# A change to a kernel

A Trainium2 kernel in Tile for eight cores. Each change is traced through the code before it is run; then its result is given, and at the end why.

## The inputs

From the reference program:

~~~python
kernel_name = 'mk_macaron_d1_jaxref_r8_d34b66'
~~~

The reference program's inputs, by name, type and shape, before any split over the cores:

~~~text
L0_attn_hidden_states: bfloat16 [1, 2048, 512]
L0_attn_Wq: bfloat16 [4096, 512]
L0_attn_Wk: bfloat16 [1024, 512]
L0_attn_Wv: bfloat16 [1024, 512]
L0_attn_Wo: bfloat16 [512, 4096]
L0_attn_Wg: bfloat16 [4096, 512]
L0_attn_Win: bfloat16 [32, 512]
L0_attn_dt_bias: bfloat16 [32]
L0_attn_A_log_bias: bfloat16 [32]
L0_attn_gnorm_w: bfloat16 [128]
L0_ffn_router_weight: bfloat16 [64, 512]
L0_ffn_router_bias: bfloat16 [64]
L0_ffn_expert_bias: bfloat16 [64, 512]
~~~

## The kernel

This version passes the check below.

~~~python
import numpy as np
import ml_dtypes
import concourse.bass as bass
import concourse.tile as tile
from concourse import mybir
BF = mybir.dt.bfloat16
F32 = mybir.dt.float32
ACT = mybir.ActivationFunctionType
ALU = mybir.AluOpType
PSUM = bass.MemoryType.PSUM
DRAM = bass.MemoryType.DRAM
GROUPS = [list(range(8))]
CORES = ("core_a", "core_b", "hbm")
P = 128
HID = 512
L = 2048
NCH = 16
NH = 4
def input_shard_spec():
    return {
        "L0_attn_Wq": (CORES, None),
        "L0_attn_Wk": (CORES, None),
        "L0_attn_Wv": (CORES, None),
        "L0_attn_Wg": (CORES, None),
        "L0_attn_Win": (CORES, None),
        "L0_attn_dt_bias": (CORES,),
        "L0_attn_A_log_bias": (CORES,),
        "L0_attn_Wo": (None, CORES),
    }
def _tables():
    inv = 1.0 / 10000.0 ** (np.arange(0, P, 2, dtype=np.float32) / P)
    ang = np.arange(L, dtype=np.float32)[None, :] * inv.astype(np.float32)[:, None]
    cos = np.concatenate([np.cos(ang), np.cos(ang)], 0)
    sin = np.concatenate([-np.sin(ang), np.sin(ang)], 0)
    idx = np.arange(P)
    b16 = lambda a: np.ascontiguousarray(a.astype(ml_dtypes.bfloat16))
    sel = np.zeros((P, 8, P), np.float32)
    for n in range(8):
        for s in range(8):
            for t in range(16):
                sel[s * 16 + t, n, n * 16 + t] = 1.0
    return dict(
        cs=b16(np.stack([cos, sin], 1)),
        ident=b16(np.eye(P)),
        ident32=np.eye(P, dtype=np.float32),
        ones=b16(np.full((P, P), 1.0 / P)),
        sel=b16(sel),
        tri=(idx[:, None] <= idx[None, :]).astype(np.float32),
        one32=np.ones((P, P), np.float32),
        mask=np.where(idx[None, :] >= idx[:, None], 0.0, -1e30).astype(np.float32),
    )
def kernel(tc: tile.TileContext, ins: dict, outs: list) -> None:
    from contextlib import ExitStack
    nc = tc.nc
    out = outs[0]
    x_d = ins["L0_attn_hidden_states"]
    with ExitStack() as es:
        const = es.enter_context(tc.tile_pool(name="const", bufs=1))
        big = es.enter_context(tc.tile_pool(name="big", bufs=1))
        work = es.enter_context(tc.tile_pool(name="work", bufs=2))
        small = es.enter_context(tc.tile_pool(name="small", bufs=4))
        psum = es.enter_context(tc.tile_pool(name="psum", bufs=1, space=PSUM))
        dram = es.enter_context(tc.tile_pool(name="dram", bufs=1, space=DRAM))
        def pst(tag, bufs, shape=(P, 512), dt=F32):
            return psum.tile(list(shape), dt, name="ps_" + tag, tag=tag, bufs=bufs)
        pid = nc.sync.partition_id()
        xv = x_d.rearrange("o (a n r t) h -> (o r) a n t h", a=2, n=8, r=8, t=16)
        xb = []
        for a in range(2):
            t = big.tile([P, HID], BF, name=f"xb{a}")
            nc.sync.dma_start(
                out=t[:],
                in_=xv[bass.ds(pid, 1), a].rearrange("o n t h -> (o n) t h"),
            )
            xb.append(t)
        tab = _tables()
        def load_const(name, dt):
            arr = tab[name]
            d = nc.inline_tensor(arr, name=f"c_{name}")
            t = const.tile(list(arr.shape), dt, name=name)
            nc.scalar.dma_start(out=t[:], in_=d[:])
            return t
        ident = load_const("ident", BF)
        rw = const.tile([64, HID], BF, name="rw")
        nc.sync.dma_start(out=rw[:], in_=ins["L0_ffn_router_weight"][:, :])
        eb = const.tile([64, HID], BF, name="eb")
        nc.sync.dma_start(out=eb[:], in_=ins["L0_ffn_expert_bias"][:, :])
        rb = const.tile([1, 64], BF, name="rb")
        nc.sync.dma_start(out=rb[:], in_=ins["L0_ffn_router_bias"][:].unsqueeze(0))
        onesrow = const.tile([1, P], BF, name="onesrow")
        nc.vector.memset(onesrow[:], 1.0)
        eps = const.tile([P, 1], F32, name="eps")
        nc.vector.memset(eps[:], 1e-5)
        def load_w(key, rows):
            nt = rows // P
            tag = {"Wq": "ktok", "Wg": "vtok"}.get(key, "raw_" + key)
            t = big.tile([P, nt, HID], BF, name="raw_" + key, tag=tag)
            nc.sync.dma_start(
                out=t[:], in_=ins["L0_attn_" + key].rearrange("(a p) h -> p a h", p=P)
            )
            return t
        win = const.tile([NH, HID], BF, name="raw_Win")
        nc.sync.dma_start(out=win[:], in_=ins["L0_attn_Win"][:, :])
        wv = load_w("Wv", 128)
        wk = load_w("Wk", 128)
        wg = load_w("Wg", 512)
        wq = load_w("Wq", 512)
        wo = load_w("Wo", 512)
        dtb = const.tile([P, NH], BF, name="dtb")
        nc.sync.dma_start(out=dtb[:], in_=ins["L0_attn_dt_bias"][:].partition_broadcast(P))
        alog = const.tile([P, NH], BF, name="alog")
        nc.sync.dma_start(
            out=alog[:], in_=ins["L0_attn_A_log_bias"][:].partition_broadcast(P)
        )
        gw = const.tile([P, 1], BF, name="gw")
        nc.sync.dma_start(out=gw[:], in_=ins["L0_attn_gnorm_w"][:].unsqueeze(1))
        tri = load_const("tri", F32)
        one32 = load_const("one32", F32)
        ident32 = load_const("ident32", F32)
        mask = load_const("mask", F32)
        ones = load_const("ones", BF)
        cs_t = load_const("cs", BF)
        sel = load_const("sel", BF)
        rwT = const.tile([P, 4, 64], BF, name="rwT")
        pt = pst("proj", 2, (P, 4, 64), BF)
        for kt in range(4):
            nc.tensor.transpose(pt[:, kt, :], rw[:, kt * P : (kt + 1) * P], ident[:64, :64])
        nc.vector.tensor_copy(rwT[:], pt[:])
        def ln_stats(src, nm):
            st = small.tile([P, 6], F32, name="st", tag="st")
            nc.vector.bn_stats(st[:], src)
            mv = small.tile([P, 2], F32, name="mv", tag="mv")
            nc.vector.bn_aggr(mv[:], st[:])
            rs = small.tile([P, 1], F32, name="rs", tag="rs")
            nc.scalar.activation(rs[:], mv[:, 1:2], ACT.Ln, bias=eps[:])
            nc.scalar.activation(rs[:], rs[:], ACT.Exp, scale=-0.5)
            return mv, rs
        def normed_T(src, mv, rs, dst):
            h = work.tile([P, HID], BF, name="h", tag="h")
            nc.vector.tensor_scalar(
                h[:], src, mv[:, 0:1], rs[:], op0=ALU.subtract, op1=ALU.mult
            )
            p = pst("proj", 2, (P, 4, P), BF)
            for kt in range(4):
                nc.tensor.transpose(p[:, kt, :], h[:, kt * P : (kt + 1) * P], ident[:])
            nc.vector.tensor_copy(dst, p[:])
        def ffn(src, dst):
            mv, rs = ln_stats(src, "f")
            hT = work.tile([P, 4, P], BF, name="hT", tag="hT")
            normed_T(src, mv, rs, hT[:])
            pl = pst("proj", 2, (P, 64))
            for kt in range(4):
                nc.tensor.matmul(pl[:], hT[:, kt, :], rwT[:, kt, :], start=kt == 0, stop=False)
            nc.tensor.matmul(pl[:], onesrow[:], rb[:], start=False, stop=True)
            m8 = small.tile([P, 8], F32, name="m8", tag="m8")
            nc.vector.max(m8[:], pl[:])
            nm = small.tile([P, 1], F32, name="nm", tag="nm")
            nc.vector.tensor_scalar(nm[:], m8[:, 0:1], -1.0, None, op0=ALU.mult)
            ex = small.tile([P, 64], F32, name="ex", tag="ex")
            z = small.tile([P, 1], F32, name="z", tag="z")
            nc.scalar.activation(ex[:], pl[:], ACT.Exp, bias=nm[:], accum_out=z[:])
            w = small.tile([P, 64], BF, name="w", tag="w")
            ws = small.tile([P, 1], F32, name="ws", tag="ws")
            nc.vector.scalar_tensor_tensor(
                w[:], pl[:], m8[:, 7:8], ex[:], op0=ALU.is_ge, op1=ALU.mult, accum_out=ws[:]
            )
            pw = pst("proj", 2, (64, P), BF)
            nc.tensor.transpose(pw[:], w[:], ident[:])
            wT = small.tile([64, P], BF, name="wT", tag="wT")
            nc.scalar.copy(wT[:], pw[:])
            pm = pst("proj", 2)
            nc.tensor.matmul(pm[:], wT[:], eb[:], start=True, stop=True)
            s2 = small.tile([P, 1], F32, name="s2", tag="s2")
            nc.vector.tensor_scalar(z[:], z[:], 2.0, None, op0=ALU.mult)
            nc.vector.reciprocal(s2[:], z[:])
            u = small.tile([P, 1], F32, name="u", tag="u")
            nc.vector.scalar_tensor_tensor(
                u[:], ws[:], s2[:], rs[:], op0=ALU.mult, op1=ALU.mult
            )
            c = small.tile([P, 1], F32, name="c", tag="c")
            nc.vector.tensor_scalar(c[:], mv[:, 0:1], u[:], -1.0, op0=ALU.mult, op1=ALU.mult)
            nc.vector.tensor_scalar(u[:], u[:], 1.0, None, op0=ALU.add)
            t = work.tile([P, HID], F32, name="t", tag="fft", bufs=1)
            nc.vector.tensor_scalar(t[:], src, u[:], c[:], op0=ALU.mult, op1=ALU.add)
            nc.vector.scalar_tensor_tensor(
                dst, pm[:], s2[:], t[:], op0=ALU.mult, op1=ALU.add
            )
        def exchange(dst, src, pattern, repeat):
            with tc.collective(replica_groups=GROUPS, shared_outs=[dst], sems=1) as cc:
                (recv,) = cc.sems
                kw = dict(repeat=pattern) if repeat else dict(rearrange=pattern)
                inc = cc.remote_dma_broadcast_einops(dst, src, remote_sem=recv, **kw)
                cc.wait_inc(recv, inc, acquire=[dst])
        x1 = []
        every = []
        for a in range(2):
            t = big.tile([P, HID], F32, name=f"x1_{a}")
            ffn(xb[a][:], t[:])
            x1.append(t)
            mv, rs = ln_stats(t[:], "n")
            hn = work.tile([P, 4, P], BF, name="hn", tag="hn")
            normed_T(t[:], mv, rs, hn[:])
            ev = big.tile([P, 8, 4, P], BF, name=f"ev{a}", tag=f"ev{a}")
            exchange(ev[:], hn[:], "R p k f -> S p R k f", True)
            hc = big.tile([P, 4, 8, P], BF, name=f"hc{a}")
            for kt in range(4):
                nc.vector.tensor_copy(
                    hc[:, kt].rearrange("p n (r t) -> p n r t", r=8),
                    ev[:, :, kt, :].rearrange("p r (n t) -> p n r t", n=8),
                )
            every.append(hc)
        def wT4(dst, srcs, scale=None):
            p = pst("proj", 2, (P, 4, P), BF)
            for i, s in enumerate(srcs):
                nc.tensor.transpose(p[:, i, :], s, ident[:])
            if scale is None:
                nc.scalar.copy(dst, p[:])
            else:
                nc.vector.tensor_scalar(dst, p[:], scale, None, op0=ALU.mult)
        sl = lambda i: slice(i * P, (i + 1) * P)
        wvT = const.tile([P, 4, 132], BF, name="wvT")
        wT4(wvT[:, :, 0:P], [wv[:, 0, sl(k)] for k in range(4)])
        pw_ = pst("proj", 2, (P, 4, NH), BF)
        for kt in range(4):
            nc.tensor.transpose(pw_[:, kt, :], win[:, sl(kt)], ident[:NH, :NH])
        nc.vector.tensor_copy(wvT[:, :, P : P + NH], pw_[:])
        wkT = const.tile([P, 4, P], BF, name="wkT")
        wT4(wkT[:], [wk[:, 0, sl(k)] for k in range(4)])
        wgT = const.tile([P, NH, 4, P], BF, name="wgT")
        wqT = const.tile([P, NH, 4, P], BF, name="wqT")
        woT = const.tile([P, NH, HID], BF, name="woT")
        for h in range(NH):
            wT4(wgT[:, h], [wg[:, h, sl(k)] for k in range(4)])
        for h in range(NH):
            wT4(wqT[:, h], [wq[:, h, sl(k)] for k in range(4)])
        gw32 = const.tile([P, 1], F32, name="gw32")
        nc.vector.tensor_copy(gw32[:], gw[:])
        for h in range(NH):
            wT4(
                woT[:, h, :].rearrange("p (a b) -> p a b", a=4),
                [wo[:, k, sl(h)] for k in range(4)],
                gw32[:],
            )
        nA = const.tile([P, NH], F32, name="nA")
        nc.scalar.activation(nA[:], alog[:], ACT.Exp)
        nc.vector.tensor_scalar(nA[:], nA[:], -1.0, None, op0=ALU.mult)
        gate, qT, qe, vw, dec = {}, {}, {}, {}, {}
        ktok = big.tile([P, NCH, P], BF, name="ktok", tag="ktok")
        vtok = big.tile([P, NCH, P], BF, name="vtok", tag="vtok")
        bcol = big.tile([P, NCH, NH], F32, name="bcol")
        cdec = big.tile([P, NCH, NH], F32, name="cdec")
        wcol = big.tile([P, NCH, NH], F32, name="wcol")
        def grp(g, kt):
            n0 = (g % 2) * 4
            return every[g // 2][:, kt, n0 : n0 + 4, :]
        def v_dt(half):
            ev = every[half]
            zt = small.tile([P, 8, NH], F32, name="zt", tag="zt", bufs=2)
            for n2 in range(4):
                p = pst("proj", 2, (P, 2, 256))
                for j in range(2):
                    n = n2 * 2 + j
                    for kt in range(4):
                        nc.tensor.matmul(
                            p[:, j, 0:132],
                            ev[:, kt, n, :],
                            wvT[:, kt, :],
                            start=kt == 0,
                            stop=kt == 3,
                        )
                c0 = half * 8 + n2 * 2
                nc.scalar.copy(vtok[:, c0 : c0 + 2, :], p[:, :, 0:P])
                nc.vector.tensor_tensor(
                    zt[:, n2 * 2 : n2 * 2 + 2, :],
                    p[:, :, P : P + NH],
                    dtb[:].unsqueeze(1).broadcast_to([P, 2, NH]),
                    op=ALU.add,
                )
            s32 = lambda nm: small.tile([P, 8, NH], F32, name=nm, tag=nm, bufs=2)
            na = s32("na")
            nc.vector.scalar_tensor_tensor(
                na[:], zt[:], -1.0, zt[:], op0=ALU.mult, op1=ALU.min
            )
            nc.scalar.activation(na[:], na[:], ACT.Exp)
            nc.scalar.activation(na[:], na[:], ACT.Ln, bias=1.0)
            dt = s32("dt")
            nc.vector.scalar_tensor_tensor(
                dt[:], zt[:], 0.0, na[:], op0=ALU.max, op1=ALU.add
            )
            g = s32("g")
            nc.vector.tensor_tensor(
                g[:], dt[:], nA[:].unsqueeze(1).broadcast_to([P, 8, NH]), op=ALU.mult
            )
            pg = pst("proj", 2, (P, 2, 32))
            gf = g[:].rearrange("p a b -> p (a b)")
            nc.tensor.matmul(pg[:, 0, :], tri[:], gf, start=True, stop=True)
            nc.tensor.matmul(pg[:, 1, :], one32[:], gf, start=True, stop=True)
            G = s32("G")
            Gf = G[:].rearrange("p a b -> p (a b)")
            nc.vector.tensor_copy(Gf, pg[:, 0, :])
            hs = slice(half * 8, half * 8 + 8)
            nc.scalar.activation(
                cdec[:, hs, :].rearrange("p a b -> p (a b)"), pg[:, 1, :], ACT.Exp
            )
            nc.vector.tensor_scalar(dt[:], dt[:], 1e-18, None, op0=ALU.max)
            nc.scalar.activation(dt[:], dt[:], ACT.Ln)
            nc.vector.tensor_tensor(bcol[:, hs, :], dt[:], G[:], op=ALU.subtract)
            wl = s32("wl")
            nc.vector.tensor_tensor(
                wl[:].rearrange("p a b -> p (a b)"),
                pg[:, 1, :],
                bcol[:, hs, :].rearrange("p a b -> p (a b)"),
                op=ALU.add,
            )
            nc.scalar.activation(wcol[:, hs, :], wl[:], ACT.Exp)
            pr = pst("proj", 2, (32, P))
            nc.tensor.transpose(pr[:], Gf, ident32[:])
            grow = small.tile([32, P], F32, name="grow", tag="grow", bufs=2)
            nc.vector.tensor_copy(grow[:], pr[:])
            erow = small.tile([32, P], BF, name="erow", tag="erow", bufs=2)
            nc.scalar.activation(erow[:], pr[:], ACT.Exp)
            gd = dram.tile([32, P], F32, name=f"gd{half}")
            ed = dram.tile([32, P], BF, name=f"ed{half}")
            nc.sync.dma_start(out=gd[:], in_=grow[:])
            nc.sync.dma_start(out=ed[:], in_=erow[:])
            return gd, ed
        def bcast(c, gd, ed):
            rs = slice((c % 8) * 4, (c % 8) * 4 + 8)
            Gb = work.tile([P, 8 * P], F32, name="Gb", tag="Gb")
            eGb = work.tile([P, 8 * P], BF, name="eGb", tag="eGb")
            nc.sync.dma_start(
                out=Gb[:], in_=gd[rs, :].rearrange("a b -> (a b)").partition_broadcast(P)
            )
            nc.sync.dma_start(
                out=eGb[:], in_=ed[rs, :].rearrange("a b -> (a b)").partition_broadcast(P)
            )
            v = lambda t: t[:].rearrange("p (n h i) -> p n h i", n=2, h=NH)
            return v(Gb), v(eGb)
        def gates(g):
            gate[g] = big.tile([P, NH, 512], BF, name="gate", tag="gate", bufs=3)
            for h in range(NH):
                p = pst("proj", 2)
                for kt in range(4):
                    nc.tensor.matmul(
                        p[:], wgT[:, h, kt, :], grp(g, kt), start=kt == 0, stop=kt == 3
                    )
                nc.scalar.activation(
                    gate[g][:, h, :], p[:], ACT.Silu
                )
        def qk(g):
            raw = work.tile([P, NH + 1, 512], BF, name="raw", tag="raw")
            sw = work.tile([P, NH + 1, 512], BF, name="sw", tag="sw", bufs=1)
            for h in (4, 0, 1, 2, 3):
                p = pst("proj", 2)
                for kt in range(4):
                    w = wkT[:, kt, :] if h == 4 else wqT[:, h, kt, :]
                    nc.tensor.matmul(p[:], w, grp(g, kt), start=kt == 0, stop=kt == 3)
                nc.scalar.copy(raw[:, h, :], p[:])
            nc.sync.dma_start(out=sw[0:64], in_=raw[64:128])
            nc.sync.dma_start(out=sw[64:128], in_=raw[0:64])
            gs = slice(g * 512, (g + 1) * 512)
            bc = lambda i: cs_t[:, i, gs].unsqueeze(1).broadcast_to([P, NH + 1, 512])
            nc.vector.tensor_tensor(raw[:], raw[:], bc(0), op=ALU.mult)
            nc.vector.tensor_tensor(sw[:], sw[:], bc(1), op=ALU.mult)
            qT[g] = big.tile([P, NH + 1, 512], BF, name="qT", tag="qT", bufs=3)
            nc.vector.tensor_tensor(qT[g][:], raw[:], sw[:], op=ALU.add)
            p = pst("proj", 2, (P, 4, P), BF)
            for j in range(4):
                nc.tensor.transpose(
                    p[:, j, :], qT[g][:, NH, sl(j)], ident[:]
                )
            nc.scalar.copy(ktok[:, g * 4 : g * 4 + 4, :], p[:])
        def decays(c, Gb, eGb):
            n = c % 2
            gm = work.tile([P, NH, P], F32, name="gm", tag="gm")
            nc.gpsimd.tensor_tensor(
                gm[:], Gb[:, n], mask[:].unsqueeze(1).broadcast_to([P, NH, P]), op=ALU.add
            )
            dec[c] = big.tile([P, NH, P], BF, name="dec", tag="dec", bufs=6)
            vw[c] = big.tile([P, NH, P], BF, name="vw", tag="vw", bufs=4)
            qe[c] = big.tile([P, NH, P], BF, name="qe", tag="qe", bufs=4)
            for h in range(NH):
                nc.scalar.activation(
                    dec[c][:, h, :], gm[:, h, :], ACT.Exp, bias=bcol[:, c, h : h + 1]
                )
            nc.gpsimd.tensor_tensor(
                vw[c][:],
                vtok[:, c, :].unsqueeze(1).broadcast_to([P, NH, P]),
                wcol[:, c, :].unsqueeze(2).broadcast_to([P, NH, P]),
                op=ALU.mult,
            )
            nc.vector.tensor_tensor(
                qe[c][:],
                qT[c // 4][:, 0:NH, sl(c % 4)],
                eGb[:, n],
                op=ALU.mult,
            )
        S32 = big.tile([P, NH, P], F32, name="S32")
        recv = [big.tile([P, 8, HID], BF, name=f"recv{a}") for a in range(2)]
        state = {}
        def chunk(c):
            cs = sl(c % 4)
            qt = qT[c // 4]
            ps = pst("s", 1, (P, NH, P))
            nc.tensor.matmul(ps[:], qt[:, NH, cs], qt[:, 0:NH, cs], start=True, stop=True)
            sd = work.tile([P, NH, P], BF, name="sd", tag="sd")
            nc.vector.tensor_tensor(sd[:], ps[:], dec[c][:], op=ALU.mult)
            py = pst("y", 2, (P, NH, P))
            nc.tensor.matmul(py[:], vtok[:, c, :], sd[:], start=True, stop=c == 0)
            if c > 0:
                sb = state["S"]
                for h in range(NH):
                    nc.tensor.matmul(
                        py[:, h, :], sb[:, h, :], qe[c][:, h, :], start=False, stop=h == NH - 1
                    )
            if c < NCH - 1:
                pc = pst("c", 1, (P, NH, P))
                nc.tensor.matmul(pc[:], ktok[:, c, :], vw[c][:], start=True, stop=True)
                if c == 0:
                    nc.vector.tensor_copy(S32[:], pc[:])
                else:
                    for h in range(NH):
                        nc.vector.scalar_tensor_tensor(
                            S32[:, h, :],
                            S32[:, h, :],
                            cdec[:, c, h : h + 1],
                            pc[:, h, :],
                            op0=ALU.mult,
                            op1=ALU.add,
                        )
                sb = work.tile([P, NH, P], BF, name="sb", tag="sb")
                nc.scalar.copy(sb[:], S32[:])
                state["S"] = sb
            sq = work.tile([P, NH, P], BF, name="sq", tag="sq")
            nc.scalar.activation(sq[:], py[:], ACT.Square)
            pss = pst("ss", 1, (P, NH, P))
            nc.tensor.matmul(pss[:], ones[:], sq[:], start=True, stop=True)
            lt = work.tile([P, NH, P], F32, name="lt", tag="lt", bufs=1)
            nc.scalar.activation(lt[:], pss[:], ACT.Ln, bias=eps[:])
            rr = work.tile([P, NH, P], BF, name="rr", tag="rr")
            nc.scalar.activation(rr[:], lt[:], ACT.Exp, scale=-0.5)
            yg = work.tile([P, NH, P], BF, name="yg", tag="yg")
            nc.vector.tensor_tensor(yg[:], py[:], gate[c // 4][:, :, cs], op=ALU.mult)
            nc.vector.tensor_tensor(yg[:], yg[:], rr[:], op=ALU.mult)
            po = pst("o", 1)
            for h in range(NH):
                nc.tensor.matmul(
                    po[:], yg[:, h, :], woT[:, h, :], start=h == 0, stop=h == NH - 1
                )
            if c % 2 == 0:
                state["o"] = work.tile([P, 2, HID], BF, name="ob", tag="ob")
            ob = state["o"]
            nc.scalar.copy(ob[:, c % 2, :], po[:])
            if c % 2 == 1:
                n = c % 8
                exchange(
                    recv[c // 8][:, n - 1 : n + 1, :], ob[:], "R (S t) c f -> S (R t) c f", False
                )
        fin = [big.tile([P, 8, HID], BF, name=f"fin{a}", tag=f"ev{a}") for a in range(2)]
        ov = out.rearrange("o (a n r t) h -> (o a) n t r h", a=2, n=8, r=8, t=16)
        def finish(a):
            pa = pst("proj", 2)
            for n in range(8):
                nc.tensor.matmul(pa[:], sel[:, n, :], recv[a][:, n, :], start=n == 0, stop=n == 7)
            x2 = work.tile([P, HID], F32, name="x2", tag="x2", bufs=1)
            nc.vector.tensor_tensor(x2[:], pa[:], x1[a][:], op=ALU.add)
            ob = work.tile([P, HID], BF, name="fo", tag="fo", bufs=1)
            ffn(x2[:], ob[:])
            exchange(fin[a][:], ob[:], "R p f -> S p R f", True)
            for n in range(8):
                nc.sync.dma_start(out=ov[a, n], in_=fin[a][n * 16 : (n + 1) * 16])
        gb = [None, None]
        for half in range(2):
            gb[half] = v_dt(half)
            gates(half * 2)
            gates(half * 2 + 1)
            qk(half * 2)
            qk(half * 2 + 1)
            for c in range(half * 8, half * 8 + 8):
                if c % 2 == 0:
                    bb = bcast(c, *gb[half])
                decays(c, *bb)
                chunk(c)
        finish(0)
        finish(1)
~~~

## The check

Each version is built for the chip and then run in the instruction-level simulator with its race detector on. The run must end, and the outputs must be finite and agree with the reference within bounds. A version can fail by a data race, a semaphore race, a deadlock, NaN or inf, wrong values, a read of memory that it has not written, or a refusal by the build. The simulator fills memory that was never written with NaN and refuses most reads of bytes that still belong to an earlier tile. Tile gives a tile its slot at its first write; tiles of one tag take their slots in the order in which the code first writes them, while other ready work may be reordered; a deadlock over slots is found when the kernel is built. The race detector takes semaphore waits and drains, with what follows from them, as order. Queue order serves between TensorE's matmuls and transposes, except in the row-tile case below; on another engine it does not order a compute instruction's write after an earlier compute instruction's read, whatever the distance. It also counts as data races, when nothing orders them, two engines on one PSUM bank and 32-partition quadrant, reads included; two matmuls from different row tiles of one tiling mode into one bank and quadrant; and two Pool instructions in which different Q7 cores both read or both write the same 16 partitions, the cores being counted from each operand's start partition. A wait on an engine's compute instruction covers its earlier compute instructions. Most reads of SBUF or PSUM bytes last written under another tensor's name are refused, padding included.

## Change 1, to the kernel above

~~~diff
--- before.py
+++ after.py
@@ -63,6 +63,7 @@
         dram = es.enter_context(tc.tile_pool(name="dram", bufs=1, space=DRAM))
         def pst(tag, bufs, shape=(P, 512), dt=F32):
             return psum.tile(list(shape), dt, name="ps_" + tag, tag=tag, bufs=bufs)
+        nc.scalar.preload_act_table_set("natural_log_exp_and_others")
         pid = nc.sync.partition_id()
         xv = x_d.rearrange("o (a n r t) h -> (o r) a n t h", a=2, n=8, r=8, t=16)
         xb = []
@@ -78,7 +79,7 @@
             arr = tab[name]
             d = nc.inline_tensor(arr, name=f"c_{name}")
             t = const.tile(list(arr.shape), dt, name=name)
-            nc.scalar.dma_start(out=t[:], in_=d[:])
+            nc.gpsimd.dma_start(out=t[:], in_=d[:])
             return t
         ident = load_const("ident", BF)
         rw = const.tile([64, HID], BF, name="rw")
@@ -93,8 +94,8 @@
         nc.vector.memset(eps[:], 1e-5)
         def load_w(key, rows):
             nt = rows // P
-            tag = {"Wq": "ktok", "Wg": "vtok"}.get(key, "raw_" + key)
-            t = big.tile([P, nt, HID], BF, name="raw_" + key, tag=tag)
+            tag = {"Wq": "ktok", "Wg": "vtok", "Wo": "gate"}.get(key, "raw_" + key)
+            t = big.tile([P, nt, HID], BF, name="raw_" + key, tag=tag, bufs=4 if tag == "gate" else 1)
             nc.sync.dma_start(
                 out=t[:], in_=ins["L0_attn_" + key].rearrange("(a p) h -> p a h", p=P)
             )
@@ -145,7 +146,11 @@
                 nc.tensor.transpose(p[:, kt, :], h[:, kt * P : (kt + 1) * P], ident[:])
             nc.vector.tensor_copy(dst, p[:])
         def ffn(src, dst):
+            for _ in ffn_steps(src, dst):
+                pass
+        def ffn_steps(src, dst):
             mv, rs = ln_stats(src, "f")
+            yield
             hT = work.tile([P, 4, P], BF, name="hT", tag="hT")
             normed_T(src, mv, rs, hT[:])
             pl = pst("proj", 2, (P, 64))
@@ -159,6 +164,7 @@
             ex = small.tile([P, 64], F32, name="ex", tag="ex")
             z = small.tile([P, 1], F32, name="z", tag="z")
             nc.scalar.activation(ex[:], pl[:], ACT.Exp, bias=nm[:], accum_out=z[:])
+            yield
             w = small.tile([P, 64], BF, name="w", tag="w")
             ws = small.tile([P, 1], F32, name="ws", tag="ws")
             nc.vector.scalar_tensor_tensor(
@@ -167,7 +173,7 @@
             pw = pst("proj", 2, (64, P), BF)
             nc.tensor.transpose(pw[:], w[:], ident[:])
             wT = small.tile([64, P], BF, name="wT", tag="wT")
-            nc.scalar.copy(wT[:], pw[:])
+            nc.vector.tensor_copy(wT[:], pw[:])
             pm = pst("proj", 2)
             nc.tensor.matmul(pm[:], wT[:], eb[:], start=True, stop=True)
             s2 = small.tile([P, 1], F32, name="s2", tag="s2")
@@ -185,14 +191,17 @@
             nc.vector.scalar_tensor_tensor(
                 dst, pm[:], s2[:], t[:], op0=ALU.mult, op1=ALU.add
             )
-        def exchange(dst, src, pattern, repeat):
-            with tc.collective(replica_groups=GROUPS, shared_outs=[dst], sems=1) as cc:
-                (recv,) = cc.sems
-                kw = dict(repeat=pattern) if repeat else dict(rearrange=pattern)
-                inc = cc.remote_dma_broadcast_einops(dst, src, remote_sem=recv, **kw)
-                cc.wait_inc(recv, inc, acquire=[dst])
+        def exchange(cc, k, dst, src, pattern, repeat):
+            kw = dict(repeat=pattern) if repeat else dict(rearrange=pattern)
+            inc = cc.remote_dma_broadcast_einops(dst, src, remote_sem=cc.sems[k], **kw)
+            cc.wait_inc(cc.sems[k], inc, acquire=[dst])
         x1 = []
         every = []
+        evs = [big.tile([P, 8, 4, P], BF, name=f"ev{a}", tag=f"ev{a}") for a in range(2)]
+        cc1 = es.enter_context(ExitStack())
+        ccg = cc1.enter_context(
+            tc.collective(replica_groups=GROUPS, shared_outs=[e[:] for e in evs], sems=2)
+        )
         for a in range(2):
             t = big.tile([P, HID], F32, name=f"x1_{a}")
             ffn(xb[a][:], t[:])
@@ -200,8 +209,8 @@
             mv, rs = ln_stats(t[:], "n")
             hn = work.tile([P, 4, P], BF, name="hn", tag="hn")
             normed_T(t[:], mv, rs, hn[:])
-            ev = big.tile([P, 8, 4, P], BF, name=f"ev{a}", tag=f"ev{a}")
-            exchange(ev[:], hn[:], "R p k f -> S p R k f", True)
+            ev = evs[a]
+            exchange(ccg, a, ev[:], hn[:], "R p k f -> S p R k f", True)
             hc = big.tile([P, 4, 8, P], BF, name=f"hc{a}")
             for kt in range(4):
                 nc.vector.tensor_copy(
@@ -209,6 +218,16 @@
                     ev[:, :, kt, :].rearrange("p r (n t) -> p n r t", n=8),
                 )
             every.append(hc)
+        cc1.close()
+        recv = [big.tile([P, 8, HID], BF, name=f"recv{a}") for a in range(2)]
+        fin = [big.tile([P, 8, HID], BF, name=f"fin{a}", tag=f"ev{a}") for a in range(2)]
+        cc = es.enter_context(
+            tc.collective(
+                replica_groups=GROUPS,
+                shared_outs=[t[:] for t in recv + fin],
+                sems=10,
+            )
+        )
         def wT4(dst, srcs, scale=None):
             p = pst("proj", 2, (P, 4, P), BF)
             for i, s in enumerate(srcs):
@@ -276,6 +295,7 @@
                     dtb[:].unsqueeze(1).broadcast_to([P, 2, NH]),
                     op=ALU.add,
                 )
+            yield
             s32 = lambda nm: small.tile([P, 8, NH], F32, name=nm, tag=nm, bufs=2)
             na = s32("na")
             nc.vector.scalar_tensor_tensor(
@@ -323,7 +343,7 @@
             ed = dram.tile([32, P], BF, name=f"ed{half}")
             nc.sync.dma_start(out=gd[:], in_=grow[:])
             nc.sync.dma_start(out=ed[:], in_=erow[:])
-            return gd, ed
+            gb[half] = (gd, ed)
         def bcast(c, gd, ed):
             rs = slice((c % 8) * 4, (c % 8) * 4 + 8)
             Gb = work.tile([P, 8 * P], F32, name="Gb", tag="Gb")
@@ -337,7 +357,7 @@
             v = lambda t: t[:].rearrange("p (n h i) -> p n h i", n=2, h=NH)
             return v(Gb), v(eGb)
         def gates(g):
-            gate[g] = big.tile([P, NH, 512], BF, name="gate", tag="gate", bufs=3)
+            gate[g] = big.tile([P, NH, 512], BF, name="gate", tag="gate", bufs=4)
             for h in range(NH):
                 p = pst("proj", 2)
                 for kt in range(4):
@@ -347,29 +367,33 @@
                 nc.scalar.activation(
                     gate[g][:, h, :], p[:], ACT.Silu
                 )
-        def qk(g):
-            raw = work.tile([P, NH + 1, 512], BF, name="raw", tag="raw")
-            sw = work.tile([P, NH + 1, 512], BF, name="sw", tag="sw", bufs=1)
-            for h in (4, 0, 1, 2, 3):
-                p = pst("proj", 2)
-                for kt in range(4):
-                    w = wkT[:, kt, :] if h == 4 else wqT[:, h, kt, :]
-                    nc.tensor.matmul(p[:], w, grp(g, kt), start=kt == 0, stop=kt == 3)
-                nc.scalar.copy(raw[:, h, :], p[:])
-            nc.sync.dma_start(out=sw[0:64], in_=raw[64:128])
-            nc.sync.dma_start(out=sw[64:128], in_=raw[0:64])
+        def qk_steps(g):
+            qT[g] = big.tile([P, NH + 1, 512], BF, name="qT", tag="qT", bufs=3)
             gs = slice(g * 512, (g + 1) * 512)
-            bc = lambda i: cs_t[:, i, gs].unsqueeze(1).broadcast_to([P, NH + 1, 512])
-            nc.vector.tensor_tensor(raw[:], raw[:], bc(0), op=ALU.mult)
-            nc.vector.tensor_tensor(sw[:], sw[:], bc(1), op=ALU.mult)
-            qT[g] = big.tile([P, NH + 1, 512], BF, name="qT", tag="qT", bufs=3)
-            nc.vector.tensor_tensor(qT[g][:], raw[:], sw[:], op=ALU.add)
-            p = pst("proj", 2, (P, 4, P), BF)
-            for j in range(4):
-                nc.tensor.transpose(
-                    p[:, j, :], qT[g][:, NH, sl(j)], ident[:]
-                )
-            nc.scalar.copy(ktok[:, g * 4 : g * 4 + 4, :], p[:])
+            for hs in ((0, 4), (1, 2), (3,)):
+                nh = len(hs)
+                raw = work.tile([P, 2, 512], BF, name="raw", tag="raw", bufs=3)
+                sw = work.tile([P, 2, 512], BF, name="sw", tag="sw", bufs=3)
+                for j, h in enumerate(hs):
+                    p = pst("proj", 2)
+                    for kt in range(4):
+                        w = wkT[:, kt, :] if h == 4 else wqT[:, h, kt, :]
+                        nc.tensor.matmul(p[:], w, grp(g, kt), start=kt == 0, stop=kt == 3)
+                    nc.scalar.copy(raw[:, j, :], p[:])
+                nc.sync.dma_start(out=sw[0:64, 0:nh], in_=raw[64:128, 0:nh])
+                nc.sync.dma_start(out=sw[64:128, 0:nh], in_=raw[0:64, 0:nh])
+                bc = lambda i: cs_t[:, i, gs].unsqueeze(1).broadcast_to([P, nh, 512])
+                st = hs[1] - hs[0] if nh == 2 else 1
+                dst = qT[g][:, hs[0] : hs[-1] + 1 : st, :]
+                nc.vector.tensor_tensor(raw[:, 0:nh], raw[:, 0:nh], bc(0), op=ALU.mult)
+                nc.vector.tensor_tensor(sw[:, 0:nh], sw[:, 0:nh], bc(1), op=ALU.mult)
+                nc.vector.tensor_tensor(dst, raw[:, 0:nh], sw[:, 0:nh], op=ALU.add)
+                if 4 in hs:
+                    p = pst("proj", 2, (P, 4, P), BF)
+                    for j in range(4):
+                        nc.tensor.transpose(p[:, j, :], qT[g][:, NH, sl(j)], ident[:])
+                    nc.vector.tensor_copy(ktok[:, g * 4 : g * 4 + 4, :], p[:])
+                yield
         def decays(c, Gb, eGb):
             n = c % 2
             gm = work.tile([P, NH, P], F32, name="gm", tag="gm")
@@ -395,18 +419,21 @@
                 eGb[:, n],
                 op=ALU.mult,
             )
-        S32 = big.tile([P, NH, P], F32, name="S32")
-        recv = [big.tile([P, 8, HID], BF, name=f"recv{a}") for a in range(2)]
         state = {}
-        def chunk(c):
+        def scores(c):
             cs = sl(c % 4)
             qt = qT[c // 4]
             ps = pst("s", 1, (P, NH, P))
             nc.tensor.matmul(ps[:], qt[:, NH, cs], qt[:, 0:NH, cs], start=True, stop=True)
             sd = work.tile([P, NH, P], BF, name="sd", tag="sd")
             nc.vector.tensor_tensor(sd[:], ps[:], dec[c][:], op=ALU.mult)
+            state["sd", c] = sd
+        def yout(c):
+            cs = sl(c % 4)
             py = pst("y", 2, (P, NH, P))
-            nc.tensor.matmul(py[:], vtok[:, c, :], sd[:], start=True, stop=c == 0)
+            nc.tensor.matmul(
+                py[:], vtok[:, c, :], state.pop(("sd", c))[:], start=True, stop=c == 0
+            )
             if c > 0:
                 sb = state["S"]
                 for h in range(NH):
@@ -416,32 +443,37 @@
             if c < NCH - 1:
                 pc = pst("c", 1, (P, NH, P))
                 nc.tensor.matmul(pc[:], ktok[:, c, :], vw[c][:], start=True, stop=True)
+                sb = work.tile([P, NH, P], BF, name="sb", tag="sb")
                 if c == 0:
-                    nc.vector.tensor_copy(S32[:], pc[:])
+                    nc.vector.tensor_copy(sb[:], pc[:])
                 else:
                     for h in range(NH):
                         nc.vector.scalar_tensor_tensor(
-                            S32[:, h, :],
-                            S32[:, h, :],
+                            sb[:, h, :],
+                            state["S"][:, h, :],
                             cdec[:, c, h : h + 1],
                             pc[:, h, :],
                             op0=ALU.mult,
                             op1=ALU.add,
                         )
-                sb = work.tile([P, NH, P], BF, name="sb", tag="sb")
-                nc.scalar.copy(sb[:], S32[:])
                 state["S"] = sb
             sq = work.tile([P, NH, P], BF, name="sq", tag="sq")
             nc.scalar.activation(sq[:], py[:], ACT.Square)
+            yg = work.tile([P, NH, P], BF, name="yg", tag="yg")
+            nc.vector.tensor_tensor(yg[:], py[:], gate[c // 4][:, :, cs], op=ALU.mult)
             pss = pst("ss", 1, (P, NH, P))
             nc.tensor.matmul(pss[:], ones[:], sq[:], start=True, stop=True)
+            state["y", c] = (yg, pss)
+        def norm(c):
+            yg, pss = state.pop(("y", c))
             lt = work.tile([P, NH, P], F32, name="lt", tag="lt", bufs=1)
             nc.scalar.activation(lt[:], pss[:], ACT.Ln, bias=eps[:])
             rr = work.tile([P, NH, P], BF, name="rr", tag="rr")
             nc.scalar.activation(rr[:], lt[:], ACT.Exp, scale=-0.5)
-            yg = work.tile([P, NH, P], BF, name="yg", tag="yg")
-            nc.vector.tensor_tensor(yg[:], py[:], gate[c // 4][:, :, cs], op=ALU.mult)
             nc.vector.tensor_tensor(yg[:], yg[:], rr[:], op=ALU.mult)
+            state["yn", c] = yg
+        def proj_out(c):
+            yg = state.pop(("yn", c))
             po = pst("o", 1)
             for h in range(NH):
                 nc.tensor.matmul(
@@ -454,32 +486,71 @@
             if c % 2 == 1:
                 n = c % 8
                 exchange(
-                    recv[c // 8][:, n - 1 : n + 1, :], ob[:], "R (S t) c f -> S (R t) c f", False
+                    cc,
+                    c // 2,
+                    recv[c // 8][:, n - 1 : n + 1, :],
+                    ob[:],
+                    "R (S t) c f -> S (R t) c f",
+                    False,
                 )
-        fin = [big.tile([P, 8, HID], BF, name=f"fin{a}", tag=f"ev{a}") for a in range(2)]
         ov = out.rearrange("o (a n r t) h -> (o a) n t r h", a=2, n=8, r=8, t=16)
-        def finish(a):
+        def finish_steps(a):
             pa = pst("proj", 2)
             for n in range(8):
                 nc.tensor.matmul(pa[:], sel[:, n, :], recv[a][:, n, :], start=n == 0, stop=n == 7)
             x2 = work.tile([P, HID], F32, name="x2", tag="x2", bufs=1)
             nc.vector.tensor_tensor(x2[:], pa[:], x1[a][:], op=ALU.add)
+            yield
             ob = work.tile([P, HID], BF, name="fo", tag="fo", bufs=1)
-            ffn(x2[:], ob[:])
-            exchange(fin[a][:], ob[:], "R p f -> S p R f", True)
+            yield from ffn_steps(x2[:], ob[:])
+            exchange(cc, 8 + a, fin[a][:], ob[:], "R p f -> S p R f", True)
             for n in range(8):
                 nc.sync.dma_start(out=ov[a, n], in_=fin[a][n * 16 : (n + 1) * 16])
+            yield
         gb = [None, None]
-        for half in range(2):
-            gb[half] = v_dt(half)
-            gates(half * 2)
-            gates(half * 2 + 1)
-            qk(half * 2)
-            qk(half * 2 + 1)
-            for c in range(half * 8, half * 8 + 8):
-                if c % 2 == 0:
-                    bb = bcast(c, *gb[half])
-                decays(c, *bb)
-                chunk(c)
-        finish(0)
-        finish(1)
+        bb = {}
+        def dec_step(c):
+            if c >= NCH:
+                return
+            if c % 2 == 0:
+                bb[c // 2] = bcast(c, *gb[c // 8])
+            decays(c, *bb[c // 2])
+        with tc.manual_schedule(engines={mybir.EngineType.Activation}):
+            va = v_dt(0)
+            next(va)
+            list(va)
+            gates(0)
+            gates(1)
+            list(qk_steps(0))
+            vb = v_dt(1)
+            next(vb)
+            gates(2)
+            gates(3)
+            nc.scalar.preload_act_table_set("natural_log_exp_and_others")
+            dec_step(0)
+            dec_step(1)
+            list(vb)
+            fillers = []
+            fa = None
+            scores(0)
+            for c in range(NCH):
+                if c % 4 == 0 and c < 12:
+                    fillers = qk_steps(c // 4 + 1)
+                yout(c)
+                dec_step(c + 2)
+                if c + 1 < NCH:
+                    if c % 4 == 3:
+                        list(fillers)
+                    else:
+                        next(fillers, None)
+                    scores(c + 1)
+                norm(c)
+                if c > 0:
+                    proj_out(c - 1)
+                if c == 10:
+                    fa = finish_steps(0)
+                if c >= 10:
+                    next(fa, None)
+            list(fa)
+            proj_out(NCH - 1)
+        list(finish_steps(1))
~~~

### Trace

1. Hunks, in the diff's order.
- A table preload is put on the ScalarE queue, and constants are loaded through `nc.gpsimd.dma_start`.
- Wo's raw tile moves to tag "gate" with 4 bufs.
- `ffn` becomes the generator `ffn_steps`, and the wT copy moves to VectorE.
- `exchange` takes a collective and a semaphore index. `evs`, `recv` and `fin` are made early. The collectives have 2 and 10 semaphores.
- `v_dt` becomes a generator that stores `gb[half]`. Gate bufs go to 4.
- `qk` becomes `qk_steps`, with groups (0,4), (1,2), (3,) and raw/sw of [P,2,512] in 3 bufs.
- `S32` is removed, so the state lives in bf16 `sb`. `chunk` is split into `scores`, `yout`, `norm` and `proj_out`.
- `finish` becomes `finish_steps`, and a new driver runs under `manual_schedule` for ScalarE.

2. Preload and constants. Does any function miss its table? The Trainium skill's ScalarE page says the back end puts a load before each activation that needs one. The preload names the set that holds exp and ln, while Silu needs another load. Nothing printed removes that load. The constant DMAs have equal dtypes on both sides, so moving them to the GpSimd queue adds no cast.

3. Tag "gate". Five tiles share four slots: raw_Wo, then gate[0] to gate[3]. Each is [P,4,512] bf16, 4096 bytes per partition. raw_Wo is written first. gate[3] takes its slot once the `woT` transposes, `[wo[:, k, sl(h)] for k in range(4)]`, have read it. Those transposes come earlier in the code and need only PE, "proj" and VectorE. No cycle forms. Space before was 3 gates plus raw_Wo, and it is 4 slots now, so it is equal.

4. Collectives. Are indices in range? The first uses k = a = 0, 1 of 2. The second uses `c // 2` = 0..7 and `8 + a` = 8, 9 of 10. Within one collective each semaphore serves one exchange, so no wait can be met by the increment of another exchange of that collective. `fin{a}` shares tag `ev{a}`. The last reads of `ev` are the four `hc` copies, which precede `cc1.close()`. How the ready signals are issued is not printed.

5. `v_dt`. `next(va)` runs to the yield, and `list(va)` runs to `gb[half] = (gd, ed)`. `dec_step(0)` reads `gb[0]` after that. `dec_step(8)` runs at c=6, long after `list(vb)` set `gb[1]`. The slice in `bcast` for c=6 is rows 24..32 of 32. This closes.

6. `qk_steps` operands. For hs=(0,4), `st` = 4 and the slice is 0:5:4, giving heads 0 and 4, which match raw j=0 and j=1. For (1,2) the slice is 1:3:1, and for (3,) it is 3:4:1. `raw[:, 0:nh]` covers what was written. The key transpose sits in the group that writes head 4. The operands are legal.

7. Order of `qk_steps` against its readers. Is every head of qT[g] written before it is read? `decays` reads `qT[c // 4][:, 0:NH, sl(c % 4)]`, all four query heads at once. Group 0 is complete before the loop because of `list(qk_steps(0))`. For the first trips:
- c=0: `fillers = qk_steps(1)`; yout(0); dec_step(2), which reads qT[0]; `next(fillers, None)` writes heads 0 and 4 of qT[1]; scores(1).
- c=1: yout(1); dec_step(3), which reads qT[0]; next writes heads 1 and 2 of qT[1]; scores(2).
- c=2: yout(2); `dec_step(c + 2)` = dec_step(4), which reads `qT[4 // 4]` = qT[1], heads 0, 1, 2, 3, columns 0..127. Head 3 has had no write: group (3,) is the third step, and the `next(fillers, None)` that runs it stands after `dec_step` in the same trip.

So the multiply into qe[4] reads qT[1][:, 3, 0:128] before `dst` for hs=(3,) is written. Tile draws a dependency from what was traced earlier, so the later write waits for this read, and not the reverse. No reordering can repair it.

8. What do those bytes hold? qT has its own tag with `bufs=3`. qT[0] took the first slot and qT[1] is the second tile, so its slot has had no earlier tile. The slot exists already, from the head 0 and 4 write at c=0. Head 3 is therefore memory that was never written, filled with NaN in the simulator. The product goes into qe[4][:, 3, :] and at yout(4) into the fourth block of `py`. The same happens at c=6 with qT[2], also a fresh slot. At c=10, dec_step(12) reads qT[3] in the slot of qT[0], whose head 3 bytes still belong to the earlier tile. All three places miss by one step.

9. Is the other reader fine? `scores(c + 1)` at c=3 follows `list(fillers)`, so scores(4) sees all heads. dec_step(5) at c=3 follows the third step, taken at c=2. Only chunks 4, 8 and 12 are hit.

10. Slots and PSUM in the driver. Banks are proj 2, s 1, y 2, c 1, ss 1, o 1, eight in all. `pss` of c is read in norm(c) before yout(c+1) rewrites it. `po` is copied in proj_out(c-1) before the next. dec has 6 bufs with a look-ahead of two, vw and qe have 4, and each release comes from an earlier yout. The forced ScalarE order follows the same code order, so no cycle is seen.

11. State in bf16. The state is rounded to bf16 each chunk, where `S32` was fp32. The matmul already took a bf16 copy, and decay damps old error, so this looks tolerable. At c ≥ 1 `sb` is a new slot of two, reading `state["S"]` from the other. This closes.

12. `finish_steps(0)` starts at c=10, after proj_out(7) at c=8 issued the last exchange into recv[0]. This closes.

13. Weighing. The early read at c=2 is certain on every schedule and arises in program order. The bytes were never written, so the first thing to go wrong should be the uninitialised read of qT[1] head 3. The refusal of an earlier tile's bytes at c=10 comes later. The forecast is a failure by a read of unwritten memory; a report as NaN is the close alternative.

Verdict before the run: it reads memory that it has not written, or goes out of bounds (chance of passing: 4 in 100).

### Result

The version read memory that it had not written, or went out of bounds.

~~~text
concourse.bass_interp.WorkerFailure: Worker process crashed during simulation: 1 (exit code 1), 2 (exit code 1), 3 (exit code 1), 4 (exit code 1), 5 (exit code 1), 6 (exit code 1), 7 (exit code 1), 8 (exit code 1)
Worker 1 raised RuntimeError: Attempt to read data for sbuf tensor qT_799 (id: 142) accessed memory that's partially uninitialized
(The other workers' errors are in this exception's `raised`, and on stderr.)
~~~

## Trying a fix

Steps 7 and 8 found this fault: the message's "partially uninitialized" SBUF tensor qT_799 is most likely qT[1], whose head 3 `dec_step(4)` reads at c=2. Running each filler before `dec_step(c + 2)` also cures the reads at c=6 and c=10.

~~~diff
--- before.py
+++ after.py
@@ -538,5 +538,4 @@
                     fillers = qk_steps(c // 4 + 1)
                 yout(c)
-                dec_step(c + 2)
                 if c + 1 < NCH:
                     if c % 4 == 3:
@@ -544,4 +543,5 @@
                     else:
                         next(fillers, None)
+                    dec_step(c + 2)
                     scores(c + 1)
                 norm(c)
~~~

The third filler, for head 3, now precedes `dec_step` at c=2, 6 and 10. At c=15 `dec_step` did nothing, so the guard drops no work. Counts and space stay the same. ScalarE's fixed order puts the raw copies before the decay exponentials, and their proj slots depend on no later work. The remaining risk is a hidden fault in the long-lived collective or the bf16 state, which the first run never reached. Chance of passing: 82 in 100.

The patched version passed the check.

The run confirms the cure for c=2; it does not test c=6 and c=10 apart, nor was the patched version run on a chip. The forecast's "which the first run never reached" is unsupported for the bf16 state: the `sb` writes of `yout(0)` to `yout(2)` precede `dec_step(4)` in the code. The patch gives up issuing look-ahead decays ahead of the fillers on ScalarE. By the code, draining the fillers at `c % 4 == 1`, with `dec_step` left in its old place, would also serve (not run).

## Why change 1 failed

The deciding rule comes from the code's order and the check's rule on unwritten memory: Tile's dependencies follow the traced order, so a read traced before a write is never made to wait for it.

In the kernel before the change `qk(half * 2)` and `qk(half * 2 + 1)` ended before any `decays` of that half.

On a chip `qe` for chunks 4, 8 and 12 would take stale bytes in head 3 and give wrong results (not run).

The trace in hindsight. The forecast was right. Steps 7 and 8 decided it, and step 9 rightly confined the early reads to chunks 4, 8 and 12. Step 10 is false in one detail: `dec` is last read in `scores`, not in `yout`, and `qe[0]` and `vw[15]` have no reader at all; the patched version keeps the same buffer counts and built, so the verdict is untouched. Step 4 left the ready signals open as unprinted, and step 11 judged the bf16 state "tolerable" by estimate; the failing run settles neither, but the patched version keeps both and passed, so neither fails the check. Step 8's account of c=10, the old bytes of `qT[0]`, was not reached by the failing run. The patched version removes that early read as well.

To carry over. When a producer is cut into generator steps interleaved with look-ahead consumers, list for each trip which slices are written before each read in program order, including the trips whose look-ahead crosses into the next group.
